# A change to a kernel

A Trainium2 kernel in raw Bass. Each change is traced through the code before it is run; then its result is given, and at the end why.

## The inputs

From the reference program:

~~~python
kernel_name = 'mk_rec_standalone_d1_rec_r8_0d486d'
~~~

The reference program's inputs, by name, type and shape:

~~~text
r_cont_features: float32 [1024, 20]
r_item_id: int32 [1024]
r_past_interactions: int32 [1024, 10]
r_price_rank: int32 [1024]
r_city: int32 [1024]
r_last_item: int32 [1024]
r_impression_index: int32 [1024]
r_past_interactions_sess: int32 [1024, 30]
r_past_actions_sess: int32 [1024, 30]
r_last_click_item: int32 [1024]
r_last_click_impression: int32 [1024]
r_last_interact_index: int32 [1024]
r_neighbor_prices: float32 [1024, 25]
r_city_platform: int32 [1024]
L0_rec_mask: bool [1024, 10]
L0_rec_emb_item: float32 [62500, 128]
L0_rec_emb_price: float32 [30, 128]
L0_rec_emb_city: float32 [6250, 128]
L0_rec_emb_imp: float32 [30, 128]
L0_rec_emb_act: float32 [10, 128]
L0_rec_emb_cp: float32 [7500, 128]
L0_rec_gru_wih0: float32 [2, 192, 256]
L0_rec_gru_whh0: float32 [2, 192, 64]
L0_rec_gru_bih0: float32 [2, 192]
L0_rec_gru_bhh0: float32 [2, 192]
L0_rec_gru_wih1: float32 [2, 192, 128]
L0_rec_gru_whh1: float32 [2, 192, 64]
L0_rec_gru_bih1: float32 [2, 192]
L0_rec_gru_bhh1: float32 [2, 192]
L0_rec_bn_g: float32 [1920]
L0_rec_bn_b: float32 [1920]
L0_rec_w1: float32 [1852, 1920]
L0_rec_b1: float32 [1852]
L0_rec_w2: float32 [256, 1920]
L0_rec_b2: float32 [256]
L0_rec_wout: float32 [256]
L0_rec_bout: float32 []
~~~

## The kernel

This version passes the check below. Parts that the changes do not touch are left out, as marked.

~~~python
from contextlib import ExitStack
import concourse.bass as bass
from concourse import mybir
ALU = mybir.AluOpType
ACT = mybir.ActivationFunctionType
F32 = mybir.dt.float32
BF16 = mybir.dt.bfloat16
I32 = mybir.dt.int32
U32 = mybir.dt.uint32
P = 128
H = 64
T = 30
B = 1024
BT = B // P
C = 2
CW = B // C
PAIRS = T // 2
PEEL = 1
NPAST = 10
FT = 15
MT = 15
H1 = 1852
N2 = 256
EPS = 1e-5
V_ITEM, V_CITY, V_CP, V_PRICE, V_IMP, V_ACT = 62500, 6250, 7500, 30, 30, 10
SMALL = T + 4
G_ITEM, G_LAST, G_LCI, G_CITY, G_CP, G_POOL = range(6)
# ... lines 28 to 30 left out
N_CONT, N_NEIGH = 20, 25
def rec_kernel(nc, d, out):
    xT_dram = nc.dram_tensor("session_x_T", (T, P, B), F32, kind="Internal").ap()
    h0_dram = nc.dram_tensor("layer0_h_T", (T, P, B), F32, kind="Internal").ap()
    small_dram = nc.dram_tensor("small_ids", (SMALL, B), BF16, kind="Internal").ap()
    ctx = ExitStack()
    with ctx:
        def sb(name, shape, dt=F32):
            return ctx.enter_context(nc.sbuf_tensor(name, shape, dt))
        def sem(name):
            return ctx.enter_context(nc.semaphore(name))
# ... lines 42 to 57 left out
        bn2 = sb("bn2", [P, 2, MT + 1])
        b1 = sb("b1", [P, MT])
        b2 = sb("b2", [P, 2])
        wout = sb("wout", [P, 2])
        bout = sb("bout", [1, 1])
        prime = sb("prime", [1, 12])
        NCOL = T + NPAST + 5
        ids = sb("ids", [P, NCOL * BT], I32)
        ids_ok = sb("ids_ok", [P, NCOL * BT], I32)
        ids_now = sb("ids_now", [P, 2, 2 * BT], I32)
        h = sb("h", [P, C, CW])
        r = sb("r", [P, C, CW])
        z = sb("z", [P, C, CW])
        n = sb("n", [P, C, CW])
        onehot = sb("onehot", [64, 2, B], BF16)
        act_rows = sb("act_rows", [64, 2, B], BF16)
        XH = sb("XH", [P, FT, B])
        E = sb("E", [P, 6, BT, P])
        work = sb("work", [P, MT * B])
        w1r = sb("w1r", [P, 2, FT, P])
        other = sb("other", [P, B])
        mv1 = sb("mv1", [P, FT, 2])
        mv2 = sb("mv2", [P, MT + 1, 2])
        st = sb("st", [P, MT + 1, 2, 6])
        std = sb("std", [P, MT + 1])
        ac = sb("ac", [P, 2, MT + 1])
        tmp = sb("tmp", [P, MT + 1])
        xs = work[:, 0:4 * B].rearrange("p (par f b) -> p par f b", par=2, f=2)
        xe = work[:, 4 * B:8 * B].rearrange("p (par f b) -> p par f b", par=2, f=2)
        ring = work[:, 8 * B:12 * B].rearrange("p (par f t e) -> p par f t e", par=2, f=2, t=BT)
        t_buf = work[:, 12 * B:13 * B].rearrange("p (c b) -> p c b", c=C)
        zh = work[:, 13 * B:14 * B].rearrange("p (c b) -> p c b", c=C)
        h1 = work[:].rearrange("p (m b) -> p m b", m=MT)
        small_i = w1r[0:SMALL, 0, 0:8, :].rearrange("p a b -> p (a b)").bitcast(I32)
        small_f = XH[0:SMALL, 0, :]
        small_g = XH[0:SMALL, 1, :]
# ... lines 94 to 98 left out
        emb_part = XH[0:30, 10, 0:3 * P].bitcast(BF16).rearrange("p (k e n) -> p k e n", k=3, e=2)
        feat_rows = XH[0:90, 6:8, :].rearrange("p a b -> p (a b)").bitcast(BF16).rearrange("p (k b) -> p k b", k=4)
        feat_oh = XH[0:90, 12:14, :].rearrange("p a b -> p (a b)").bitcast(BF16).rearrange("p (k b) -> p k b", k=4)
        eflat = E[:].rearrange("p s t e -> p (s t e)")
        w2s = eflat[:, 0:16 * N2].rearrange("p (k n) -> p k n", k=16)
        h2 = eflat[:, 16 * N2:16 * N2 + 2 * B].rearrange("p (m b) -> p m b", m=2)
        sq = work[:, 0:B]
        srow = work[0:1, B:4 * B].rearrange("p (k b) -> p k b", k=3)
        s_sb = work[0:1, 4 * B:5 * B]
        y = work[0:1, 0:B]
        ps = ctx.enter_context(nc.psum_tensor("ps", [P, 8, CW], F32))
        ps_r, ps_z, ps_xn = ps[:, 0:2, :], ps[:, 2:4, :], ps[:, 4:6, :]
        ps_hn, ps_t = ps[:, 6, :], ps[:, 7, :]
# ... lines 112 to 126 left out
        s_xd = [sem(f"pair_x_stored{i}") for i in range(2)]
# ... lines 128 to 137 left out
        s_ft, s_fe = sem("feature_product"), sem("feature_evacuated")
        s_frow = sem("feature_rows_loaded")
        s_foh = sem("feature_onehots")
        s_fx = sem("feature_vector_ops")
# ... lines 142 to 145 left out
        s_oth2 = sem("other_sums_placed")
        s_c2 = sem("cont_squared")
        s_sqrt = sem("deviation")
        s_app = sem("features_normalised")
        s_w1 = [sem(f"w1_loaded{i}") for i in range(2)]
        s_m1 = sem("dense1_product")
        s_m1e = sem("dense1_relu")
        s_st = sem("dense1_stats")
        s_w2l = sem("w2_loaded")
        s_w2 = sem("w2_scaled")
        s_m2 = sem("dense2_product")
        s_b2 = sem("dense2_bias")
        s_m2e = sem("dense2_relu")
        s_y = sem("logit")
        s_ye = sem("output_ready")
        s_out = sem("output_stored")
        s_tick_pool, s_tick_sp = sem("tick_pool"), sem("tick_sp")
        N_W = 19
        L1N = 2 * T
        def col(j):
            return ids_ok[:, j * BT:(j + 1) * BT]
        block = ctx.enter_context(nc.Block())
        @block.sync
        def _(sp):
# ... lines 170 to 172 left out
            for dst, src in ((ident[:], d["ident"]), (cmp_act[:], d["cmp_act"]), (cmp_emb[:], d["cmp_emb"]),
# ... lines 174 to 176 left out
                             (bn1[:], d["bn1"]), (bn2[:], d["bn2"]), (b1[:], d["b1"]), (b2[:], d["b2"])):
                sp.dma_start(dst, src).then_inc(s_pre_w, 16)
            sp.wait_ge(s_dve, 1)
            for l in range(2):
# ... lines 181 to 190 left out
            def load_x(S, par):
                sp.dma_start(xs[:, par, 0, :], xT_dram[S]).then_inc(s_xs[par], 16)
                sp.dma_start(xs[:, par, 1, :], xT_dram[T - 1 - S]).then_inc(s_xs[par], 16)
            def load_actions(S, par):
                sp.dma_start(act_rows[0:32, par, :], small_dram[S].partition_broadcast(32)).then_inc(s_ar[par], 16)
                sp.dma_start(act_rows[32:64, par, :], small_dram[T - 1 - S].partition_broadcast(32)).then_inc(s_ar[par], 16)
            def load1(S, par):
                sp.dma_start(xs[:, par, 0, :], h0_dram[S]).then_inc(s_xs[par], 16)
                sp.dma_start(xs[:, par, 1, :], h0_dram[T - 1 - S]).then_inc(s_xs[par], 16)
            def store_h(S):
                for c in range(C):
                    sp.wait_ge(s_h, 2 * S + c + 3)
                    sp.dma_start(h0_dram[S, 0:H, c * CW:(c + 1) * CW], h[0:H, c, :]).then_inc(s_hs[c], 16)
                    sp.dma_start(h0_dram[T - 1 - S, H:P, c * CW:(c + 1) * CW], h[H:P, c, :]).then_inc(s_hs[c], 16)
            sp.wait_ge(s_small, 16)
            load_actions(0, 0)
            sp.wait_ge(s_xd[0], 33)
            load_x(0, 0)
            with sp.Fori(0, (T // 2 - PEEL) // 2) as i:
                for u in range(2):
                    S = i * 2 + u
# ... lines 212 to 215 left out
                    store_h(S)
                    sp.wait_ge(s_xd[(u + 1) % 2], (i + (u + 1) // 2) * 32 + 33)
                    load_x(S + 1, (u + 1) % 2)
            sp.wait_ge(s_xd[0], 32 * 8 + 1)
            sp.wait_ge(s_xd[1], 32 * 7 + 1)
            with sp.Fori((T // 2 - PEEL) // 2, T // 2 - 1) as i:
                for u in range(2):
                    S = i * 2 + u
# ... lines 224 to 239 left out
            with sp.Fori(0, T // 2 - 1) as i:
                for u in range(2):
                    S = i * 2 + u
# ... lines 243 to 248 left out
            sp.wait_ge(s_c2, 1)
            sp.dma_start(other[R_CONT:R_CONT + N_CONT, :], d["cont_T"]).then_inc(s_oth, 16)
            sp.dma_start(other[R_NEIGH:R_NEIGH + N_NEIGH, :], d["neigh_T"]).then_inc(s_oth, 16)
            sp.dma_start(wout[:], d["wout"]).then_inc(s_oth, 16)
            sp.dma_start(bout[:], d["bout"]).then_inc(s_oth, 16)
            for m in range(2):
                sp.dma_start(w1r[:, m], d["w1"][m]).then_inc(s_w1[m], 16)
            sp.wait_ge(s_sum, 2)
            for k, row in enumerate((R_SUM2, R_SQ, R_SECOND)):
                sp.dma_start(other[row:row + 1, :], srow[:, k, :]).then_inc(s_oth2, 16)
            sp.wait_ge(s_ft, 6)
            sp.dma_start(w2s, d["w2"]).then_inc(s_w2l, 16)
            with sp.Fori(1, MT // 2) as i:
                for u in range(2):
                    m = i * 2 + u
                    sp.wait_ge(s_m1, m * 2 - 2)
                    sp.dma_start(w1r[:, u], d["w1"][m]).then_inc(s_w1[u], 16)
            sp.wait_ge(s_m1, 2 * (MT - 1) - 2)
            sp.dma_start(w1r[:, 0], d["w1"][MT - 1]).then_inc(s_w1[0], 16)
            sp.wait_ge(s_ye, 1)
            sp.dma_start(out, y).then_inc(s_out, 16)
            sp.wait_ge(s_out, 16)
        @block.gpsimd
        def _(pool):
            pool.wait_ge(s_idok, 3)
            def gather(dst, idx, table, done):
                pool.indirect_dma_start(dst, None, table,
                                        bass.IndirectOffsetOnAxis(ap=idx.bitcast(U32), axis=0)).then_inc(done, 16)
            def gather_pair(j, par, first=False):
                nc.gpsimd.tensor_copy(ids_now[:, par, :], ids_ok[:, bass.ds(j * (2 * BT), 2 * BT)]).then_inc(s_now, 1)
                pool.wait_ge(s_now, j + 1)
                pool.sem_inc(s_tick_pool, 1)
                for f in range(2):
                    for b in range(BT):
                        gather(ring[:, par, f, b, :], ids_now[:, par, f * BT + b:f * BT + b + 1], d["emb_item"],
                               s_gath[par])
            gather_pair(0, 0)
            gather_pair(1, 1)
            with pool.Fori(1, PAIRS // 2) as i:
                for u in range(2):
                    j = i * 2 + u
                    pool.wait_ge(s_t, (j - 1) * 4)
                    gather_pair(j, u)
            pool.wait_ge(s_t, (PAIRS - 2) * 4)
            gather_pair(PAIRS - 1, 0)
            at = T + NPAST
            for slot, table in ((G_ITEM, "emb_item"), (G_LAST, "emb_item"), (G_LCI, "emb_item"),
                                (G_CITY, "emb_city"), (G_CP, "emb_cp")):
                for b in range(BT):
                    gather(E[:, slot, b, :], col(at + slot)[:, b:b + 1], d[table], s_fgath)
            for b in range(BT):
                gather(E[:, G_POOL, b, :], col(T)[:, b:b + 1], d["emb_item"], s_fring)
            pool.wait_ge(s_t, PAIRS * 4)
            with pool.Fori(1, NPAST) as k:
                pool.wait_ge(s_fpool, k)
                nc.gpsimd.tensor_copy(ids_now[:, 1, 0:BT], ids_ok[:, bass.ds((k + T) * BT, BT)]).then_inc(s_fnow, 1)
                pool.wait_ge(s_fnow, k)
                pool.sem_inc(s_tick_pool, 1)
                for b in range(BT):
                    gather(ring[:, 1, 0, b, :], ids_now[:, 1, b:b + 1], d["emb_item"], s_fring)
        @block.tensor
        def _(pe):
            pe.wait_ge(s_pre_w, 16 * N_W)
            pe.wait_ge(s_dve, 5)
            nc.tensor.matmul(ps_hn[0:V_ACT, 0:384], act_T[:], wa[:].rearrange("p f g n -> p (f g n)"),
                             start=True, stop=True).then_inc(s_tabps, 1)
            def transpose_quarter(q, par, w_gath, w_ev):
                if q == 0:
                    pe.wait_ge(s_gath[par], w_gath)
                pe.wait_ge(s_ev, w_ev)
                f, half = q // 2, q % 2
                for k in range(4):
                    last = nc.tensor.transpose(ps_t[:, k * P:(k + 1) * P], ring[:, par, f, 4 * half + k, :], ident[:])
                last.then_inc(s_t, 1)
# ... lines 323 to 335 left out
            def h_product(l, c, N):
                pe.wait_ge(s_h, N + 1 + 2 * l)
                nc.tensor.matmul(ps_r[:, c, :], wh[l][:, 0, :], h[:, c, :], start=False, stop=True,
                                 skip_group_check=True).then_inc(s_pr, 1)
                pe.wait_ge(s_t1, N + 1)
                nc.tensor.matmul(ps_hn, wh[l][:, 2, :], h[:, c, :], start=True, stop=True).then_inc(s_phn, 1)
                nc.tensor.matmul(ps_z[:, c, :], wh[l][:, 1, :], h[:, c, :], start=False, stop=True,
                                 skip_group_check=True).then_inc(s_pz, 1)
# ... lines 344 to 347 left out
            with pe.Fori(0, (T // 2 - PEEL) // 2) as i:
                for u in range(2):
                    S = i * 2 + u
# ... lines 351 to 362 left out
            with pe.Fori((T // 2 - PEEL) // 2, T // 2) as i:
                for u in range(2):
                    S = i * 2 + u
# ... lines 366 to 370 left out
            with pe.Fori(T // 2, T) as i:
                for u in range(2):
                    S = i * 2 + u
                    pe.wait_ge(s_xs[u], (i + 1) * 32)
                    for c in range(C):
                        x_product(1, c, u, S * 2 + c)
                        h_product(1, c, S * 2 + c)
            pe.wait_ge(s_fgath, 16 * BT * 5)
            pe.wait_ge(s_fpool, NPAST)
            pe.wait_ge(s_max, 2 * T + 2)
            for k, (slot, x) in enumerate(FEATURES):
# ... lines 382 to 384 left out
                for half in range(2):
# ... lines 386 to 389 left out
                    else:
                        if k == 6:
                            pe.wait_ge(s_foh, 1)
                        last = nc.tensor.matmul(bank, emb_tab[:, slot, :], feat_oh[:, k - 6, half * CW:(half + 1) * CW],
                                                start=True, stop=True)
                last.then_inc(s_ft, 1)
            pe.wait_ge(s_fe, 10)
            for k in range(6):
# ... lines 398 to 403 left out
                    last = nc.tensor.matmul(ps[0:1, 2 + half, :], ones[:], sq[:, half * CW:(half + 1) * CW],
                                            start=(k == 0), stop=(k == 5))
                last.then_inc(s_sqp, 1)
            pe.wait_ge(s_app, 2)
            def dense1(m, par, w_w1):
                pe.wait_ge(s_w1[par], w_w1)
                for half in range(2):
                    bank = ps[:, 4 + 2 * par + half, :]
                    for k in range(FT):
                        last = nc.tensor.matmul(bank, w1r[:, par, k, :], XH[:, k, half * CW:(half + 1) * CW],
                                                start=(k == 0), stop=(k == FT - 1))
                    last.then_inc(s_m1, 1)
            dense1(0, 0, 16)
            dense1(1, 1, 16)
            with pe.Fori(1, MT // 2) as i:
                for u in range(2):
                    pe.wait_ge(s_m1e, (i * 2 + u - 1) * 2)
                    dense1(i * 2 + u, u, (i + 1) * 16)
            pe.wait_ge(s_m1e, (MT - 2) * 2)
            dense1(MT - 1, 0, 16 * (MT // 2 + 1))
            pe.wait_ge(s_w2, 1)
            for m in range(2):
                for k in range(MT + 1):
                    last = nc.tensor.matmul(ps[:, m, 0:1], w2s[:, k, m * P:(m + 1) * P], std[:, k:k + 1],
                                            start=(k == 0), stop=(k == MT))
            last.then_inc(s_b2, 1)
            pe.wait_ge(s_w2, 2)
            for m in range(2):
                for half in range(2):
                    for k in range(MT + 1):
                        rhs = h1[:, k, half * CW:(half + 1) * CW] if k < MT else other[:, half * CW:(half + 1) * CW]
                        last = nc.tensor.matmul(ps[:, 4 + 2 * m + half, :], w2s[:, k, m * P:(m + 1) * P], rhs,
                                                start=(k == 0), stop=(k == MT))
                    last.then_inc(s_m2, 1)
            pe.wait_ge(s_m2e, 4)
            for half in range(2):
                for m in range(2):
                    last = nc.tensor.matmul(ps[0:1, 2 + half, :], wout[:, m:m + 1], h2[:, m, half * CW:(half + 1) * CW],
                                            start=(m == 0), stop=(m == 1))
            last.then_inc(s_y, 1)
        @block.scalar
        def _(act):
            act.wait_ge(s_pre_w, 16 * N_W)
            act.wait_ge(s_dve, 5)
            def evacuate(j, q, par):
                act.wait_ge(s_t, j * 4 + q + 1)
                nc.scalar.activation(xe[:, par, q // 2, (q % 2) * CW:(q % 2 + 1) * CW], ps_t, ACT.Copy).then_inc(s_ev, 1)
            def store_pair(j, par):
                act.wait_ge(s_ev, j * 4 + 5)
                act.dma_start(xT_dram[j], xe[:, par, 0, :]).then_inc(s_xd[par], 16)
                act.dma_start(xT_dram[T - 1 - j], xe[:, par, 1, :]).then_inc(s_xd[par], 16)
            def gates(l, c, N):
                act.wait_ge(s_pr, N + 1)
                nc.scalar.activation(r[:, c, :], ps_r[:, c, :], ACT.Sigmoid, bias=brz[:, l, 0:1]).then_inc(s_r, 1)
                act.wait_ge(s_pz, N + 1)
                nc.scalar.activation(z[:, c, :], ps_z[:, c, :], ACT.Sigmoid, bias=brz[:, l, 1:2]).then_inc(s_z, 1)
            def new(l, c, N):
                act.wait_ge(s_t2, N + 1)
                nc.scalar.activation(n[:, c, :], t_buf[:, c, :], ACT.Tanh, bias=bih[:, l, 2:3]).then_inc(s_n, 1)
            for j in range(PEEL):
                for q in range(4):
                    evacuate(j, q, j % 2)
                store_pair(j, j % 2)
            with act.Fori(0, (T // 2 - PEEL) // 2) as i:
                for u in range(2):
                    S = i * 2 + u
                    j, jp = S + PEEL, (u + PEEL) % 2
                    act.wait_ge(s_xd[jp], (i + (u + PEEL) // 2) * 32 + 1)
                    evacuate(j, 0, jp)
                    gates(0, 0, S * 2)
# ... lines 474 to 486 left out
            for k, (slot, x) in enumerate(FEATURES):
                act.wait_ge(s_ft, k + 1)
                bk = 2 * (k % 4)
                nc.scalar.activation(XH[:, x, :], ps[:, bk:bk + 2, :].rearrange("p a b -> p (a b)"), ACT.Copy)\
                    .then_inc(s_fe, 1)
            act.wait_ge(s_fe, 10)
            for k in range(6):
                if k:
                    act.wait_ge(s_sqp, k)
                nc.scalar.activation(sq, XH[:, k, :], ACT.Square).then_inc(s_sq, 1)
            act.wait_ge(s_oth, 64)
            nc.scalar.activation(other[R_CONT2:R_CONT2 + N_CONT, :], other[R_CONT:R_CONT + N_CONT, :], ACT.Square)\
                .then_inc(s_c2, 1)
            act.wait_ge(s_fx, 6)
            nc.scalar.activation(tmp[:, 0:FT], tmp[:, 0:FT], ACT.Sqrt).then_inc(s_sqrt, 1)
            act.wait_ge(s_fx, 10)
            for k in range(1, FT, 2):
                last = nc.scalar.activation(XH[:, k, :], XH[:, k, :], ACT.Identity, bias=std[:, k:k + 1],
                                            scale=ac[:, 0, k:k + 1])
            last.then_inc(s_app, 1)
            def relu1(m, par):
                for half in range(2):
                    act.wait_ge(s_m1, m * 2 + half + 1)
                    nc.scalar.activation(h1[:, m, half * CW:(half + 1) * CW], ps[:, 4 + 2 * par + half, :], ACT.Relu,
                                         bias=b1[:, bass.ds(m, 1)]).then_inc(s_m1e, 1)
            act.wait_ge(s_oth2, 48)
            with act.Fori(0, MT // 2) as i:
                for u in range(2):
                    relu1(i * 2 + u, u)
            relu1(MT - 1, 0)
            act.wait_ge(s_fx, 13)
            nc.scalar.activation(tmp[:], tmp[:], ACT.Sqrt).then_inc(s_sqrt, 1)
            act.wait_ge(s_fx, 18)
            for m in range(2):
                for half in range(2):
                    act.wait_ge(s_m2, 2 * m + half + 1)
                    nc.scalar.activation(h2[:, m, half * CW:(half + 1) * CW], ps[:, 4 + 2 * m + half, :], ACT.Relu,
                                         bias=tmp[:, m:m + 1]).then_inc(s_m2e, 1)
            act.wait_ge(s_y, 1)
            nc.scalar.activation(y, ps[0:1, 2:4, :].rearrange("p a b -> p (a b)"), ACT.Sigmoid, bias=bout[:])\
                .then_inc(s_ye, 1)
        @block.vector
        def _(dve):
            V = nc.vector
# ... lines 531 to 535 left out
            V.memset(h[:], 0.0).then_inc(s_h, 2)
            V.memset(prime[:, 0:1], 0.0).then_inc(s_zc, 2)
            V.memset(prime[:, 1:2], 0.0).then_inc(s_t1, 1)
            V.memset(prime[:, 2:3], 0.0).then_inc(s_ev, 1)
            for c in range(C):
                V.memset(prime[:, 6 + c:7 + c], 0.0).then_inc(s_hs[c], 1)
                V.memset(prime[:, 8 + c:9 + c], 0.0).then_inc(s_xd[c], 1)
            V.memset(prime[:, 5:6], 0.0).then_inc(s_fpool, 1)
            V.memset(prime[:, 3:4], 0.0).then_inc(s_px, 2)
            V.memset(XH[:, X_SESS, :], -3.0e38).then_inc(s_max, 2)
            dve.wait_ge(s_ids, 48)
            n_item = (T + NPAST + 3) * BT
            ranges = ((0, n_item, V_ITEM), (n_item, n_item + BT, V_CITY), (n_item + BT, n_item + 2 * BT, V_CP))
            for a, b, v in ranges:
                last = V.tensor_scalar(ids_neg[:, a:b], ids[:, a:b], 0.0, float(v), ALU.is_lt, ALU.mult)
            V.tensor_scalar(small_f, small_i, 0.0, small_lim[:, 0:1], ALU.is_lt, ALU.mult).then_inc(s_idok, 1)
            dve.wait_ge(s_idok, 1)
            V.tensor_tensor(ids_neg, ids[:], ids_neg, ALU.add)
            V.tensor_tensor(small_g, small_i, small_f, ALU.add).then_inc(s_idok, 1)
            dve.wait_ge(s_idok, 2)
            for a, b, v in ranges:
# ... lines 557 to 559 left out
            dve.wait_ge(s_pre_w, 16 * N_W)
            V.tensor_tensor(brz[:], bih[:], bhh[:], ALU.add).then_inc(s_dve, 4)
            dve.wait_ge(s_tabps, 1)
            count = [5]
            def link(ins):
                ins.then_inc(s_dve, 1)
                count[0] += 1
                dve.wait_ge(s_dve, count[0])
            for parts, rest, src in ((part, part_rest, ps_hn[0:V_ACT, 0:384]), (emb_part, emb_rest, emb_s[:])):
# ... lines 569 to 572 left out
                link(V.tensor_copy(parts[:, 2], rest[:, 1]))
            V.memset(prime[:, 4:5], 0.0).then_inc(s_tabps, 1)
            def build_onehot(S, par, w_rows):
                dve.wait_ge(s_ar[par], w_rows)
                dve.wait_ge(s_px, S * 2)
                V.tensor_scalar(onehot[:, par, :], act_rows[:, par, :], cmp_act[:], None, ALU.is_equal).then_inc(s_oh, 1)
            def cell(l, c, N, w_store):
                dve.wait_ge(s_r, N + 1)
# ... lines 581 to 583 left out
                dve.wait_ge(s_t1, N + 2)
                V.tensor_tensor(t_buf[:, c, :], t_buf[:, c, :], ps_xn[:, c, :], ALU.add).then_inc(s_t2, 1)
                dve.wait_ge(s_z, N + 1)
                V.tensor_tensor(zh[:, c, :], z[:, c, :], h[:, c, :], ALU.mult).then_inc(s_zh, 1)
                dve.wait_ge(s_zh, N + 1)
                V.tensor_scalar(z[:, c, :], z[:, c, :], -1.0, 1.0, ALU.mult, ALU.add).then_inc(s_zc, 1)
# ... lines 590 to 597 left out
            with dve.Fori(0, T // 2 - 1) as i:
                for u in range(2):
                    S = i * 2 + u
# ... lines 601 to 611 left out
            def cell_max(c, N):
                cell(1, c, N, None)
                dve.wait_ge(s_h, N + 5)
                dve.wait_ge(s_max, N - (2 * T - 2))
                V.tensor_tensor(XH[:, X_SESS, c * CW:(c + 1) * CW], XH[:, X_SESS, c * CW:(c + 1) * CW],
                                h[:, c, :], ALU.max).then_inc(s_max, 1)
# ... lines 618 to 624 left out
            with dve.Fori(T // 2 + NPAST - 1, T) as i:
                for u in range(2):
                    for c in range(C):
                        cell_max(c, i * 4 + 2 * u + c)
            V.memset(other[:], 0.0).then_inc(s_c2, 1)
            dve.wait_ge(s_frow, 64)
            V.tensor_scalar(feat_oh[:, :, :], feat_rows[:, :, :], cmp_emb[:], None, ALU.is_equal).then_inc(s_foh, 1)
            dve.wait_ge(s_fe, 10)
            dve.wait_ge(s_foh, 1)
            for o, a, b in ((X_INTER, X_ITEM, X_POOL), (X_ILAST, X_ITEM, X_LAST), (X_ILC, X_ITEM, X_LCI),
                            (X_IMPL, X_IMP, X_LII)):
                last = V.tensor_tensor(XH[:, o, :], XH[:, a, :], XH[:, b, :], ALU.mult)
            last.then_inc(s_fx, 1)
            dve.wait_ge(s_sqp, 6)
            V.tensor_copy(s_sb, ps[0:1, 0:2, :].rearrange("p a b -> p (a b)"))
            V.tensor_copy(srow[:, 1, :], ps[0:1, 2:4, :].rearrange("p a b -> p (a b)")).then_inc(s_sum, 1)
            dve.wait_ge(s_sum, 1)
            V.tensor_tensor(srow[:, 0, :], s_sb, s_sb, ALU.mult).then_inc(s_fx, 1)
            dve.wait_ge(s_fx, 2)
            V.tensor_tensor(srow[:, 2, :], srow[:, 0, :], srow[:, 1, :], ALU.subtract).then_inc(s_fx, 1)
            dve.wait_ge(s_fx, 3)
            V.tensor_scalar(srow[:, 2, :], srow[:, 2, :], 0.5, None, ALU.mult).then_inc(s_sum, 1)
            def stats(src, k):
                for half in range(2):
                    last = V.bn_stats(st[:, k, half, :], src[:, half * CW:(half + 1) * CW])
                return last
            def fold(mv, bn, count, w):
                V.tensor_scalar(tmp[:, 0:count], mv[:, 0:count, 1], EPS, None, ALU.add).then_inc(s_fx, 1)
                dve.wait_ge(s_sqrt, 1 if w == 6 else 2)
                V.reciprocal(std[:, 0:count], tmp[:, 0:count]).then_inc(s_fx, 1)
                dve.wait_ge(s_fx, w + 1)
                V.tensor_tensor(ac[:, 0, 0:count], std[:, 0:count], bn[:, 0, 0:count], ALU.mult).then_inc(s_fx, 1)
                dve.wait_ge(s_fx, w + 2)
                V.tensor_tensor(ac[:, 1, 0:count], ac[:, 0, 0:count], mv[:, 0:count, 0], ALU.mult).then_inc(s_fx, 1)
                dve.wait_ge(s_fx, w + 3)
                V.tensor_tensor(std[:, 0:count], bn[:, 1, 0:count], ac[:, 1, 0:count], ALU.subtract).then_inc(s_fx, 1)
            for k in range(FT):
                last = stats(XH[:, k, :], k)
            last.then_inc(s_fx, 1)
            dve.wait_ge(s_fx, 4)
            for k in range(FT):
                last = V.bn_aggr(mv1[:, k, :], st[:, k, :, :].rearrange("p a b -> p (a b)"))
            last.then_inc(s_fx, 1)
            dve.wait_ge(s_fx, 5)
            fold(mv1, bn1, FT, 6)
            dve.wait_ge(s_fx, 10)
            for k in range(0, FT, 2):
                last = V.tensor_scalar(XH[:, k, :], XH[:, k, :], ac[:, 0, k:k + 1], std[:, k:k + 1], ALU.mult, ALU.add)
            last.then_inc(s_app, 1)
            dve.wait_ge(s_oth2, 48)
            dve.wait_ge(s_c2, 2)
            stats(other, MT)
            with dve.Fori(0, MT) as m:
                for half in range(2):
                    dve.wait_ge(s_m1e, m * 2 + half + 1)
                    V.bn_stats(st[:, m, half, :], h1[:, m, half * CW:(half + 1) * CW]).then_inc(s_st, 1)
            dve.wait_ge(s_st, 2 * MT)
            dve.wait_ge(s_app, 2)
            V.memset(prime[:, 6:7], 0.0).then_inc(s_fx, 1)
            dve.wait_ge(s_fx, 11)
            for k in range(MT + 1):
                last = V.bn_aggr(mv2[:, k, :], st[:, k, :, :].rearrange("p a b -> p (a b)"))
            last.then_inc(s_fx, 1)
            dve.wait_ge(s_fx, 12)
            fold(mv2, bn2, MT + 1, 13)
            dve.wait_ge(s_fx, 17)
            V.memset(prime[:, 7:8], 0.0).then_inc(s_w2, 1)
            dve.wait_ge(s_b2, 1)
            V.tensor_tensor(tmp[:, 0:2], ps[:, 0:2, 0], b2[:], ALU.add).then_inc(s_fx, 1)
            for k in range(MT + 1):
                last = V.tensor_scalar(w2s[:, k, :], w2s[:, k, :], ac[:, 0, k:k + 1], None, ALU.mult)
            last.then_inc(s_w2, 1)
FEATURES = ((G_ITEM, X_ITEM), (G_POOL, X_POOL), (G_LAST, X_LAST), (G_LCI, X_LCI), (G_CITY, X_CITY), (G_CP, X_CP),
            (0, X_PRICE), (1, X_IMP), (1, X_LCIMP), (1, X_LII))
def kernel(**a):
# ... lines 700 to 704 left out
    def w(name):
        return v["L0_rec_" + name]
    def tiles(x):
        x = x.reshape(B, -1)
        return x.reshape(BT, P, -1).transpose(1, 2, 0)
    sess = v["r_past_interactions_sess"]
    order = [t for j in range(PAIRS) for t in (j, T - 1 - j)]
    cols = [tiles(sess[:, order]), tiles(v["r_past_interactions"])]
# ... lines 713 to 718 left out
    def wih(x):
        return x.transpose(2, 0, 1).reshape(x.shape[2], 2, 3, H)
    def gates(x0, x1):
        return np.stack([x.reshape(2, 3, H).transpose(0, 2, 1).reshape(P, 3) for x in (x0, x1)], axis=1)
    def other(x, axis):
        x = np.moveaxis(x, axis, 0)
        res = np.zeros((MT * P + P,) + x.shape[1:], x.dtype)
        res[0:H1] = x[N_CONT:N_CONT + H1]
        o = MT * P
        e = N_CONT + H1
        res[o + R_CONT:o + R_CONT + N_CONT] = x[0:N_CONT]
        for k, dst in enumerate((R_SUM2, R_SQ, R_SECOND)):
            res[o + dst] = x[e + k]
        res[o + R_CONT2:o + R_CONT2 + N_CONT] = x[e + 3:e + 3 + N_CONT]
        res[o + R_NEIGH:o + R_NEIGH + N_NEIGH] = x[e + 3 + N_CONT:]
        return res
    w1 = np.zeros((MT * P, FT * P), np.float32)
    w1[0:H1] = w("w1")
    b1 = np.zeros((MT * P,), np.float32)
    b1[0:H1] = w("b1")
    arrays = {
# ... lines 740 to 756 left out
        "emb_cp": w("emb_cp"),
        "bn1": np.stack([w("bn_g"), w("bn_b")]).reshape(2, FT, P).transpose(2, 0, 1),
        "bn2": np.stack([other(w("bn_g"), 0), other(w("bn_b"), 0)]).reshape(2, MT + 1, P).transpose(2, 0, 1),
        "w1": w1.reshape(MT, P, FT, P).transpose(0, 3, 2, 1),
        "b1": b1.reshape(MT, P).T,
        "w2": other(w("w2"), 1).reshape(MT + 1, P, N2).transpose(1, 0, 2),
        "b2": w("b2").reshape(2, P).T,
# ... lines 764 to 770 left out
    aps = {k: nc.dram_tensor("in_" + k, x.shape, mybir.dt.from_np(x.dtype), kind="ExternalInput").ap()
           for k, x in arrays.items()}
    out = nc.dram_tensor("out", (1, B), F32, kind="ExternalOutput").ap()
# ... lines 774 to 777 left out
~~~

## The check

Each version is built for the chip and then run in the instruction-level simulator with its race detector on. The run must end, and the outputs must be finite and agree with the reference within bounds. A version can fail by a data race, a semaphore race, a deadlock, NaN or inf, wrong values, a read of memory that it has not written, or a refusal by the build. The simulator fills memory that was never written with NaN and refuses most reads of bytes that still belong to an earlier tile. The race detector takes semaphore waits and drains, with what follows from them, as order. Queue order serves between TensorE's matmuls and transposes, except in the row-tile case below; on another engine it does not order a compute instruction's write after an earlier compute instruction's read, whatever the distance. It also counts as data races, when nothing orders them, two engines on one PSUM bank and 32-partition quadrant, reads included; two matmuls from different row tiles of one tiling mode into one bank and quadrant; and two Pool instructions in which different Q7 cores both read or both write the same 16 partitions, the cores being counted from each operand's start partition. A wait on an engine's compute instruction covers its earlier compute instructions. Most reads of SBUF or PSUM bytes last written under another tensor's name are refused, padding included.

## Change 1, to the kernel above

~~~diff
--- before.py
+++ after.py
@@ -4,6 +4,7 @@
 ALU = mybir.AluOpType
 ACT = mybir.ActivationFunctionType
 F32 = mybir.dt.float32
+F32R = mybir.dt.float32r
 BF16 = mybir.dt.bfloat16
 I32 = mybir.dt.int32
 U32 = mybir.dt.uint32
@@ -15,7 +16,7 @@
 C = 2
 CW = B // C
 PAIRS = T // 2
-PEEL = 1
+PEEL = 3
 NPAST = 10
 FT = 15
 MT = 15
@@ -65,29 +66,40 @@
         ids = sb("ids", [P, NCOL * BT], I32)
         ids_ok = sb("ids_ok", [P, NCOL * BT], I32)
         ids_now = sb("ids_now", [P, 2, 2 * BT], I32)
-        h = sb("h", [P, C, CW])
-        r = sb("r", [P, C, CW])
-        z = sb("z", [P, C, CW])
-        n = sb("n", [P, C, CW])
-        onehot = sb("onehot", [64, 2, B], BF16)
-        act_rows = sb("act_rows", [64, 2, B], BF16)
-        XH = sb("XH", [P, FT, B])
-        E = sb("E", [P, 6, BT, P])
-        work = sb("work", [P, MT * B])
-        w1r = sb("w1r", [P, 2, FT, P])
         other = sb("other", [P, B])
         mv1 = sb("mv1", [P, FT, 2])
-        mv2 = sb("mv2", [P, MT + 1, 2])
-        st = sb("st", [P, MT + 1, 2, 6])
-        std = sb("std", [P, MT + 1])
-        ac = sb("ac", [P, 2, MT + 1])
-        tmp = sb("tmp", [P, MT + 1])
+        st = sb("st", [P, FT, 2, 6])
+        std = sb("std", [P, FT])
+        ac = sb("ac", [P, 2, FT])
+        tmp = sb("tmp", [P, FT])
+        st2 = sb("st2", [P, 2, 2, 6])
+        mv2 = sb("mv2", [P, 2, 2])
+        fold2 = sb("fold2", [P, 2, 5])
+        w2r = sb("w2r", [P, 3, N2])
+        w1r = sb("w1r", [P, 2, FT, P])
+        with nc.sbuf_tensor("XH", [P, FT, B], F32) as XH:
+            pass
+        x_lo = sb("x_lo", [P, FT, B], F32R)
+        with ExitStack() as gru:
+            def gb(name, shape, dt=F32):
+                return gru.enter_context(nc.sbuf_tensor(name, shape, dt))
+            h = gb("h", [P, C, CW])
+            r = gb("r", [P, C, CW])
+            z = gb("z", [P, C, CW])
+            n = gb("n", [P, C, CW])
+            onehot = gb("onehot", [64, 2, B], BF16)
+            act_rows = gb("act_rows", [64, 2, B], BF16)
+            E = gb("E", [P, 6, BT, P])
+            work = gb("work", [P, 14 * B])
+        x_hi = sb("x_hi", [P, FT, B], F32R)
+        h1 = sb("h1", [P, 2, B])
+        w_hi = sb("w_hi", [P, 2, FT, P], F32R)
+        w_lo = sb("w_lo", [P, 2, FT, P], F32R)
         xs = work[:, 0:4 * B].rearrange("p (par f b) -> p par f b", par=2, f=2)
         xe = work[:, 4 * B:8 * B].rearrange("p (par f b) -> p par f b", par=2, f=2)
         ring = work[:, 8 * B:12 * B].rearrange("p (par f t e) -> p par f t e", par=2, f=2, t=BT)
         t_buf = work[:, 12 * B:13 * B].rearrange("p (c b) -> p c b", c=C)
         zh = work[:, 13 * B:14 * B].rearrange("p (c b) -> p c b", c=C)
-        h1 = work[:].rearrange("p (m b) -> p m b", m=MT)
         small_i = w1r[0:SMALL, 0, 0:8, :].rearrange("p a b -> p (a b)").bitcast(I32)
         small_f = XH[0:SMALL, 0, :]
         small_g = XH[0:SMALL, 1, :]
@@ -99,13 +111,11 @@
         emb_part = XH[0:30, 10, 0:3 * P].bitcast(BF16).rearrange("p (k e n) -> p k e n", k=3, e=2)
         feat_rows = XH[0:90, 6:8, :].rearrange("p a b -> p (a b)").bitcast(BF16).rearrange("p (k b) -> p k b", k=4)
         feat_oh = XH[0:90, 12:14, :].rearrange("p a b -> p (a b)").bitcast(BF16).rearrange("p (k b) -> p k b", k=4)
-        eflat = E[:].rearrange("p s t e -> p (s t e)")
-        w2s = eflat[:, 0:16 * N2].rearrange("p (k n) -> p k n", k=16)
-        h2 = eflat[:, 16 * N2:16 * N2 + 2 * B].rearrange("p (m b) -> p m b", m=2)
         sq = work[:, 0:B]
         srow = work[0:1, B:4 * B].rearrange("p (k b) -> p k b", k=3)
         s_sb = work[0:1, 4 * B:5 * B]
-        y = work[0:1, 0:B]
+        h2 = h1
+        y = other[0:1, :]
         ps = ctx.enter_context(nc.psum_tensor("ps", [P, 8, CW], F32))
         ps_r, ps_z, ps_xn = ps[:, 0:2, :], ps[:, 2:4, :], ps[:, 4:6, :]
         ps_hn, ps_t = ps[:, 6, :], ps[:, 7, :]
@@ -148,13 +158,15 @@
         s_sqrt = sem("deviation")
         s_app = sem("features_normalised")
         s_w1 = [sem(f"w1_loaded{i}") for i in range(2)]
+        s_hi, s_lo = sem("w1_high_part"), sem("w1_low_part")
+        s_xhi = sem("x_high_part")
         s_m1 = sem("dense1_product")
         s_m1e = sem("dense1_relu")
-        s_st = sem("dense1_stats")
-        s_w2l = sem("w2_loaded")
-        s_w2 = sem("w2_scaled")
+        s_bn = sem("second_norm_step")
+        s_dev = sem("second_deviation")
+        s_norm = sem("tile_normalised")
+        s_w2 = [sem(f"w2_loaded{i}") for i in range(3)]
         s_m2 = sem("dense2_product")
-        s_b2 = sem("dense2_bias")
         s_m2e = sem("dense2_relu")
         s_y = sem("logit")
         s_ye = sem("output_ready")
@@ -256,15 +268,22 @@
             sp.wait_ge(s_sum, 2)
             for k, row in enumerate((R_SUM2, R_SQ, R_SECOND)):
                 sp.dma_start(other[row:row + 1, :], srow[:, k, :]).then_inc(s_oth2, 16)
-            sp.wait_ge(s_ft, 6)
-            sp.dma_start(w2s, d["w2"]).then_inc(s_w2l, 16)
-            with sp.Fori(1, MT // 2) as i:
+            sp.dma_start(w2r[:, 2], d["w2"][:, MT]).then_inc(s_w2[2], 16)
+            for m in range(2):
+                sp.dma_start(w2r[:, m], d["w2"][:, m]).then_inc(s_w2[m], 16)
+            with sp.Fori(0, MT // 2) as i:
                 for u in range(2):
                     m = i * 2 + u
-                    sp.wait_ge(s_m1, m * 2 - 2)
-                    sp.dma_start(w1r[:, u], d["w1"][m]).then_inc(s_w1[u], 16)
-            sp.wait_ge(s_m1, 2 * (MT - 1) - 2)
-            sp.dma_start(w1r[:, 0], d["w1"][MT - 1]).then_inc(s_w1[0], 16)
+                    if u == 0:
+                        sp.wait_ge(s_lo, m + 1)
+                        sp.dma_start(w1r[:, u], d["w1"][m + 2]).then_inc(s_w1[u], 16)
+                        sp.wait_ge(s_m2, m + 2)
+                        sp.dma_start(w2r[:, u], d["w2"][:, m + 2]).then_inc(s_w2[u], 16)
+                    else:
+                        sp.wait_ge(s_lo, m + 1)
+                        sp.dma_start(w1r[:, u], d["w1"][m + 2]).then_inc(s_w1[u], 16)
+                        sp.wait_ge(s_m2, m + 2)
+                        sp.dma_start(w2r[:, u], d["w2"][:, m + 2]).then_inc(s_w2[u], 16)
             sp.wait_ge(s_ye, 1)
             sp.dma_start(out, y).then_inc(s_out, 16)
             sp.wait_ge(s_out, 16)
@@ -404,41 +423,41 @@
                     last = nc.tensor.matmul(ps[0:1, 2 + half, :], ones[:], sq[:, half * CW:(half + 1) * CW],
                                             start=(k == 0), stop=(k == 5))
                 last.then_inc(s_sqp, 1)
-            pe.wait_ge(s_app, 2)
-            def dense1(m, par, w_w1):
-                pe.wait_ge(s_w1[par], w_w1)
+            def dense1(m, par, w_m1e):
+                pe.wait_ge(s_lo, m + 1)
+                pe.wait_ge(s_m1e, w_m1e)
                 for half in range(2):
                     bank = ps[:, 4 + 2 * par + half, :]
+                    cols = slice(half * CW, (half + 1) * CW)
                     for k in range(FT):
-                        last = nc.tensor.matmul(bank, w1r[:, par, k, :], XH[:, k, half * CW:(half + 1) * CW],
-                                                start=(k == 0), stop=(k == FT - 1))
+                        if isinstance(m, int) and m == 0 and half == 0:
+                            pe.wait_ge(s_app, k + 1)
+                        nc.tensor.matmul(bank, w_lo[:, par, k, :], x_hi[:, k, cols], start=(k == 0), stop=False)
+                        nc.tensor.matmul(bank, w_hi[:, par, k, :], x_lo[:, k, cols], start=False, stop=False)
+                        last = nc.tensor.matmul(bank, w_hi[:, par, k, :], x_hi[:, k, cols], start=False,
+                                                stop=(k == FT - 1))
                     last.then_inc(s_m1, 1)
-            dense1(0, 0, 16)
-            dense1(1, 1, 16)
-            with pe.Fori(1, MT // 2) as i:
-                for u in range(2):
-                    pe.wait_ge(s_m1e, (i * 2 + u - 1) * 2)
-                    dense1(i * 2 + u, u, (i + 1) * 16)
-            pe.wait_ge(s_m1e, (MT - 2) * 2)
-            dense1(MT - 1, 0, 16 * (MT // 2 + 1))
-            pe.wait_ge(s_w2, 1)
-            for m in range(2):
-                for k in range(MT + 1):
-                    last = nc.tensor.matmul(ps[:, m, 0:1], w2s[:, k, m * P:(m + 1) * P], std[:, k:k + 1],
-                                            start=(k == 0), stop=(k == MT))
-            last.then_inc(s_b2, 1)
-            pe.wait_ge(s_w2, 2)
-            for m in range(2):
-                for half in range(2):
-                    for k in range(MT + 1):
-                        rhs = h1[:, k, half * CW:(half + 1) * CW] if k < MT else other[:, half * CW:(half + 1) * CW]
-                        last = nc.tensor.matmul(ps[:, 4 + 2 * m + half, :], w2s[:, k, m * P:(m + 1) * P], rhs,
-                                                start=(k == 0), stop=(k == MT))
-                    last.then_inc(s_m2, 1)
+            def dense2(w_norm, slot, w_w2, rhs, start=False, stop=False):
+                pe.wait_ge(s_norm, w_norm)
+                pe.wait_ge(s_w2[slot], w_w2)
+                for m2 in range(2):
+                    for half in range(2):
+                        last = nc.tensor.matmul(ps[:, 2 * m2 + half, :], w2r[:, slot, m2 * P:(m2 + 1) * P],
+                                                rhs[:, half * CW:(half + 1) * CW], start=start, stop=stop,
+                                                skip_group_check=True)
+                last.then_inc(s_m2, 1)
+            dense1(0, 0, 2)
+            dense2(1, 2, 16, other, start=True)
+            with pe.Fori(0, MT // 2) as i:
+                for u in range(2):
+                    m = i * 2 + u
+                    dense1(m + 1, 1 - u, m * 2 + 2)
+                    dense2(m + 2, u, (i + 1) * 16, h1[:, u, :])
+            dense2(MT + 1, 0, 16 * (MT // 2 + 1), h1[:, 0, :], stop=True)
             pe.wait_ge(s_m2e, 4)
             for half in range(2):
                 for m in range(2):
-                    last = nc.tensor.matmul(ps[0:1, 2 + half, :], wout[:, m:m + 1], h2[:, m, half * CW:(half + 1) * CW],
+                    last = nc.tensor.matmul(ps[0:1, 4 + half, :], wout[:, m:m + 1], h2[:, m, half * CW:(half + 1) * CW],
                                             start=(m == 0), stop=(m == 1))
             last.then_inc(s_y, 1)
         @block.scalar
@@ -461,6 +480,8 @@
                 act.wait_ge(s_t2, N + 1)
                 nc.scalar.activation(n[:, c, :], t_buf[:, c, :], ACT.Tanh, bias=bih[:, l, 2:3]).then_inc(s_n, 1)
             for j in range(PEEL):
+                if j >= 2:
+                    act.wait_ge(s_xd[j % 2], 32 * (j // 2) + 1)
                 for q in range(4):
                     evacuate(j, q, j % 2)
                 store_pair(j, j % 2)
@@ -500,30 +521,43 @@
             act.wait_ge(s_fx, 6)
             nc.scalar.activation(tmp[:, 0:FT], tmp[:, 0:FT], ACT.Sqrt).then_inc(s_sqrt, 1)
             act.wait_ge(s_fx, 10)
-            for k in range(1, FT, 2):
-                last = nc.scalar.activation(XH[:, k, :], XH[:, k, :], ACT.Identity, bias=std[:, k:k + 1],
-                                            scale=ac[:, 0, k:k + 1])
-            last.then_inc(s_app, 1)
+            act.wait_ge(s_oth2, 48)
+            def split_hi(m, par, w_w1, w_m1):
+                act.wait_ge(s_w1[par], w_w1)
+                if w_m1 is not None:
+                    act.wait_ge(s_m1, w_m1)
+                nc.scalar.activation(w_hi[:, par], w1r[:, par], ACT.Copy).then_inc(s_hi, 1)
+            split_hi(0, 0, 16, None)
+            for k in range(FT):
+                nc.scalar.activation(XH[:, k, :], XH[:, k, :], ACT.Identity, bias=std[:, k:k + 1],
+                                     scale=ac[:, 0, k:k + 1]).then_inc(s_xhi, 1)
+                act.wait_ge(s_xhi, 2 * k + 1)
+                nc.scalar.activation(x_hi[:, k, :], XH[:, k, :], ACT.Copy).then_inc(s_xhi, 1)
+            split_hi(1, 1, 16, None)
+            def deviation(par, w_bn):
+                act.wait_ge(s_bn, w_bn)
+                nc.scalar.activation(fold2[:, par, 0:1], fold2[:, par, 0:1], ACT.Sqrt).then_inc(s_dev, 1)
             def relu1(m, par):
+                act.wait_ge(s_m2, m)
                 for half in range(2):
                     act.wait_ge(s_m1, m * 2 + half + 1)
-                    nc.scalar.activation(h1[:, m, half * CW:(half + 1) * CW], ps[:, 4 + 2 * par + half, :], ACT.Relu,
+                    nc.scalar.activation(h1[:, par, half * CW:(half + 1) * CW], ps[:, 4 + 2 * par + half, :], ACT.Relu,
                                          bias=b1[:, bass.ds(m, 1)]).then_inc(s_m1e, 1)
-            act.wait_ge(s_oth2, 48)
+                deviation(par, m * 7 + 10)
+            deviation(0, 3)
             with act.Fori(0, MT // 2) as i:
                 for u in range(2):
-                    relu1(i * 2 + u, u)
+                    m = i * 2 + u
+                    relu1(m, u)
+                    split_hi(m + 2, u, (i + 2) * 16, m * 2 + 2)
             relu1(MT - 1, 0)
-            act.wait_ge(s_fx, 13)
-            nc.scalar.activation(tmp[:], tmp[:], ACT.Sqrt).then_inc(s_sqrt, 1)
-            act.wait_ge(s_fx, 18)
+            act.wait_ge(s_m2, MT + 1)
             for m in range(2):
                 for half in range(2):
-                    act.wait_ge(s_m2, 2 * m + half + 1)
-                    nc.scalar.activation(h2[:, m, half * CW:(half + 1) * CW], ps[:, 4 + 2 * m + half, :], ACT.Relu,
-                                         bias=tmp[:, m:m + 1]).then_inc(s_m2e, 1)
+                    nc.scalar.activation(h2[:, m, half * CW:(half + 1) * CW], ps[:, 2 * m + half, :], ACT.Relu,
+                                         bias=b2[:, m:m + 1]).then_inc(s_m2e, 1)
             act.wait_ge(s_y, 1)
-            nc.scalar.activation(y, ps[0:1, 2:4, :].rearrange("p a b -> p (a b)"), ACT.Sigmoid, bias=bout[:])\
+            nc.scalar.activation(y, ps[0:1, 4:6, :].rearrange("p a b -> p (a b)"), ACT.Sigmoid, bias=bout[:])\
                 .then_inc(s_ye, 1)
         @block.vector
         def _(dve):
@@ -539,6 +573,7 @@
             V.memset(prime[:, 2:3], 0.0).then_inc(s_ev, 1)
             for c in range(C):
                 V.memset(prime[:, 6 + c:7 + c], 0.0).then_inc(s_hs[c], 1)
+                V.memset(prime[:, 10 + c:11 + c], 0.0).then_inc(s_m1e, 1)
                 V.memset(prime[:, 8 + c:9 + c], 0.0).then_inc(s_xd[c], 1)
             V.memset(prime[:, 5:6], 0.0).then_inc(s_fpool, 1)
             V.memset(prime[:, 3:4], 0.0).then_inc(s_px, 2)
@@ -667,33 +702,45 @@
             last.then_inc(s_fx, 1)
             dve.wait_ge(s_fx, 5)
             fold(mv1, bn1, FT, 6)
-            dve.wait_ge(s_fx, 10)
-            for k in range(0, FT, 2):
-                last = V.tensor_scalar(XH[:, k, :], XH[:, k, :], ac[:, 0, k:k + 1], std[:, k:k + 1], ALU.mult, ALU.add)
-            last.then_inc(s_app, 1)
+            def split_lo(m, par, w_m1):
+                if w_m1 is not None:
+                    dve.wait_ge(s_m1, w_m1)
+                dve.wait_ge(s_hi, m + 1)
+                V.tensor_tensor(w_lo[:, par], w1r[:, par], w_hi[:, par], ALU.subtract).then_inc(s_lo, 1)
+            def normalise(par, m, src, col, at):
+                for half in range(2):
+                    if m is not None:
+                        dve.wait_ge(s_m1e, m * 2 + half + 3)
+                    last = V.bn_stats(st2[:, par, half, :], src[:, half * CW:(half + 1) * CW])
+                last.then_inc(s_bn, 1)
+                dve.wait_ge(s_bn, at + 1)
+                V.bn_aggr(mv2[:, par, :], st2[:, par].rearrange("p a b -> p (a b)")).then_inc(s_bn, 1)
+                dve.wait_ge(s_bn, at + 2)
+                V.tensor_scalar(fold2[:, par, 0:1], mv2[:, par, 1:2], EPS, None, ALU.add).then_inc(s_bn, 1)
+                dve.wait_ge(s_dev, 1 if m is None else m + 2)
+                V.reciprocal(fold2[:, par, 1:2], fold2[:, par, 0:1]).then_inc(s_bn, 1)
+                dve.wait_ge(s_bn, at + 4)
+                V.tensor_tensor(fold2[:, par, 2:3], fold2[:, par, 1:2], bn2[:, 0, col], ALU.mult).then_inc(s_bn, 1)
+                dve.wait_ge(s_bn, at + 5)
+                V.tensor_tensor(fold2[:, par, 3:4], fold2[:, par, 2:3], mv2[:, par, 0:1], ALU.mult).then_inc(s_bn, 1)
+                dve.wait_ge(s_bn, at + 6)
+                V.tensor_tensor(fold2[:, par, 4:5], bn2[:, 1, col], fold2[:, par, 3:4], ALU.subtract).then_inc(s_bn, 1)
+                dve.wait_ge(s_bn, at + 7)
+                V.tensor_scalar(src, src, fold2[:, par, 2:3], fold2[:, par, 4:5], ALU.mult, ALU.add).then_inc(s_norm, 1)
             dve.wait_ge(s_oth2, 48)
+            split_lo(0, 0, None)
+            for k in range(FT):
+                dve.wait_ge(s_xhi, 2 * k + 2)
+                V.tensor_tensor(x_lo[:, k, :], XH[:, k, :], x_hi[:, k, :], ALU.subtract).then_inc(s_app, 1)
+            split_lo(1, 1, None)
             dve.wait_ge(s_c2, 2)
-            stats(other, MT)
-            with dve.Fori(0, MT) as m:
-                for half in range(2):
-                    dve.wait_ge(s_m1e, m * 2 + half + 1)
-                    V.bn_stats(st[:, m, half, :], h1[:, m, half * CW:(half + 1) * CW]).then_inc(s_st, 1)
-            dve.wait_ge(s_st, 2 * MT)
-            dve.wait_ge(s_app, 2)
-            V.memset(prime[:, 6:7], 0.0).then_inc(s_fx, 1)
-            dve.wait_ge(s_fx, 11)
-            for k in range(MT + 1):
-                last = V.bn_aggr(mv2[:, k, :], st[:, k, :, :].rearrange("p a b -> p (a b)"))
-            last.then_inc(s_fx, 1)
-            dve.wait_ge(s_fx, 12)
-            fold(mv2, bn2, MT + 1, 13)
-            dve.wait_ge(s_fx, 17)
-            V.memset(prime[:, 7:8], 0.0).then_inc(s_w2, 1)
-            dve.wait_ge(s_b2, 1)
-            V.tensor_tensor(tmp[:, 0:2], ps[:, 0:2, 0], b2[:], ALU.add).then_inc(s_fx, 1)
-            for k in range(MT + 1):
-                last = V.tensor_scalar(w2s[:, k, :], w2s[:, k, :], ac[:, 0, k:k + 1], None, ALU.mult)
-            last.then_inc(s_w2, 1)
+            normalise(0, None, other[:], slice(MT, MT + 1), 0)
+            with dve.Fori(0, MT // 2) as i:
+                for u in range(2):
+                    m = i * 2 + u
+                    normalise(u, m, h1[:, u, :], bass.ds(m, 1), m * 7 + 7)
+                    split_lo(m + 2, u, m * 2 + 2)
+            normalise(0, MT - 1, h1[:, 0, :], slice(MT - 1, MT), 7 * MT)
 FEATURES = ((G_ITEM, X_ITEM), (G_POOL, X_POOL), (G_LAST, X_LAST), (G_LCI, X_LCI), (G_CITY, X_CITY), (G_CP, X_CP),
             (0, X_PRICE), (1, X_IMP), (1, X_LCIMP), (1, X_LII))
 def kernel(**a):
@@ -732,7 +779,7 @@
         res[o + R_CONT2:o + R_CONT2 + N_CONT] = x[e + 3:e + 3 + N_CONT]
         res[o + R_NEIGH:o + R_NEIGH + N_NEIGH] = x[e + 3 + N_CONT:]
         return res
-    w1 = np.zeros((MT * P, FT * P), np.float32)
+    w1 = np.zeros(((MT + 1) * P, FT * P), np.float32)
     w1[0:H1] = w("w1")
     b1 = np.zeros((MT * P,), np.float32)
     b1[0:H1] = w("b1")
@@ -757,7 +804,7 @@
         "emb_cp": w("emb_cp"),
         "bn1": np.stack([w("bn_g"), w("bn_b")]).reshape(2, FT, P).transpose(2, 0, 1),
         "bn2": np.stack([other(w("bn_g"), 0), other(w("bn_b"), 0)]).reshape(2, MT + 1, P).transpose(2, 0, 1),
-        "w1": w1.reshape(MT, P, FT, P).transpose(0, 3, 2, 1),
+        "w1": w1.reshape(MT + 1, P, FT, P).transpose(0, 3, 2, 1),
         "b1": b1.reshape(MT, P).T,
         "w2": other(w("w2"), 1).reshape(MT + 1, P, N2).transpose(1, 0, 2),
         "b2": w("b2").reshape(2, P).T,
~~~

### Trace

1. The diff in order, by hunk.
 - `F32R` is added; `PEEL` goes 1 to 3.
 - SBUF: `XH` is opened and closed, then `x_lo` is allocated; `h`, `r`, `z`, `n`, `onehot`, `act_rows`, `E`, `work` sit in a closed stack under `x_hi`, `h1`, `w_hi`, `w_lo`. `w2r`, `st2`, `fold2` are new.
 - `w2s` goes; `h2 = h1`; `y` is a row of `other`.
 - Semaphores `s_hi`, `s_lo`, `s_xhi`, `s_bn`, `s_dev`, `s_norm`, `s_w2[3]` are added.
 - SP streams `w1` and `w2` tiles. PE runs `dense1` as three float32r products (banks 4-7) and `dense2` as one running accumulation (banks 0-3); the logit moves to banks 4-5.
 - ACT splits, normalises and does relu per tile; DVE primes `s_m1e` by 2 and normalises each tile. `w1` is padded to 16 tiles.

2. PEEL. `(T // 2 - PEEL) // 2` is 6, so the first loops cover S = 0..11 and the next start at S = 12, with no gap. On ACT, j = 2 waits `s_xd[0]` for 33, the prime plus both stores of pair 0. Loop i=0, u=0: j=3, `jp`=1, wait (0+2)... corrected: (0+3)//2 is 1, so the wait is 33, pair 1 stored. u=1: j=4, wait 65, pairs 0 and 2. Last, i=5, u=1: j=14, wait (5+2)*32+1 = 225, pairs 0..12 even. SP at S=11 also waits 225 and loads pair 12, then waits 257 and 225, all 8 and 7 pairs. Stores of one parity are never in flight for two pairs, so no wait can be met by a mixture. Pool's pair 2 needs `s_t` 4, which peeled pair 0 gives. Peel and loop transposes on PE and the ACT tail are partly left out; the printed counts fit.

3. Layout. Does it fit? `work` shrinks by 4 KiB and `w2r` adds 3 KiB. The overlay is 60+8+15+15 = 98 KiB over a closed group of 16+8+24+56 = 104 KiB, and `x_lo` takes exactly `XH`'s size. The total does not grow materially.

4. Can `XH` be read after `x_lo` overwrites it under another name? ACT writes `XH[:, k, :]` (`s_xhi` 2k+1), copies to `x_hi` (2k+2), and DVE waits 2k+2 before `V.tensor_tensor(x_lo[:, k, :], XH[:, k, :], x_hi[:, k, :], ALU.subtract)`. It reads slice k as XH and writes the same bytes at the same element positions. XH slice k has no later reader. PE reads `x_lo` after `s_app` k+1. Every byte was last written under the name read.

5. Who still uses the closed group when `x_hi`, `h1`, `w_hi`, `w_lo` are first written? `x_hi` covers 24 KiB of cell buffers, `E`, and `work` 0..3B (`sq`, part of `srow`). `h1` covers 3B..5B, `w_hi` 5B to 8.75B, `w_lo` to 12.5B. `act.wait_ge(s_oth2, 48)` stands before `split_hi(0, ...)`: the `srow` stores have landed. Behind it stand `s_sum` 2, thus `s_sqp` 6 on PE, thus every PE read of `sq`, `E` and `xs`, and DVE's earlier work on the ring and `h`. `s_sb` was read before `s_fx` 2. DVE writes `w_lo` only after `s_hi` 1. The SP layer loops are partly left out; a load left unconsumed there cannot be judged.

6. First normalisation. ACT waits `s_fx` 10: stats 4, aggr 5, then fold's 6, 7, 8, 9, 10. That covers DVE's reads of XH, and PE's XH reads lie behind `s_sqp`. `st`, `std`, `ac`, `tmp` now hold FT columns and are used only with FT. The removed block's waits (`s_st`, `s_b2`, `s_fx` 11 and up) have no remaining reader.

7. Weight split counts. Tile t gives `s_hi` t+1 and `s_lo` t+1. SP at m waits `s_lo` m+1 before reloading `w1r[:, u]`; that subtract followed ACT's copy, so both readers are done. ACT then waits (i+2)*16: for m=0, 32; for m=13, 128, eight odd tiles 1..15. Tile 15 exists through `MT + 1`. `w_hi` is rewritten after `s_m1` 2m+2, `w_lo` likewise, so PE has finished tile m. `w2[:, 15]` at m=13 is inside 16 entries.

8. `dense1` banks. The prime gives `s_m1e` 2. Tile m+1 waits 2m+2, meaning relus 0..m-1, the earlier user of its two banks. m=13: 28, relus 0..12, tile 14 in slot `1 - u` = 0. Tile 0 writes banks 4-5 after ACT evacuated the features (`s_fe` 10). Can the prime and ACT's increments be confused? ACT's first relu needs `s_m1` 1, produced only after PE passed 2, so no.

9. `dense2`. `other` gives `s_norm` 1 and tile m gives m+2; PE waits 1, m+2, and last 16 for tile 14. `s_w2[0]` last needs 128: eight even loads. SP's reload waits `s_m2` m+2, tile m's product. Banks 0-3 get `start=True` once each with 128 partitions. The Skill's PSUM page says `first_mm` clears the bits of that bank and later products add; nothing else touches 0-3 until ACT's read after `s_m2` 16. DVE's `s_sum` reads precede `s_norm` 1.

10. DVE chain. `other` takes `s_bn` 1..7, tile m takes 7m+8..7m+14. ACT's `deviation` waits 3, then 7m+10: 10 for tile 0, 108 for tile 14, where `at` is 105. `s_dev` is 1, then m+2. Does tile 0 overwrite `fold2[:, 0, 2:3]` while the pass over `other` reads it? `s_norm` is not waited there, but DVE waits `s_bn` 8, on a `bn_stats` issued after that pass, and a wait on a compute instruction covers the engine's earlier compute instructions. Later tiles have the same cover. `mv2` and `st2` are reused after waits on their readers.

11. `h1` reuse. relu m waits `s_m2` m, which is tile m-2's product; m=2 needs 2, tile 0. The `h2` writes wait 16. `y` overwrites row 0 of `other` long after `dense2` read it. The logit takes banks 4-5 after `s_m2e` 4, past relu 14.

12. Cycle? PE order is d1(0), d2(other), d1(1), d2(0), d1(2), d2(1). d1(2) needs `s_lo` 3: DVE after normalise 0, ACT after relu 0, SP's `w1[2]` after `s_lo` 1. d1(3) needs `w1[3]`, behind `s_m2` 2, which d2(0) gives earlier in PE's order. In the middle, m=6: SP loads `w1[8]` after `s_m2` 7 (d2 of tile 5), issued before d1(7). Last, m=13: SP waits `s_m2` 15, tile 13, before the final step. No cycle shows.

13. Operands and values. All `dense1` operands are F32R, written by ACT Copy or a DVE subtract with F32R outputs; moving width is 512, output fp32 in one bank. The Trainium skill does not say how float32r rounds; keeping hi and lo parts with three products drops only lo·lo. `b2` as bias replaces the old shift fold, because the shift is now inside the normalised tiles. Rows of zero gamma give finite zeros.

14. No fault stands. The riskiest access is `x_lo` over `XH`, closed by `dve.wait_ge(s_xhi, 2 * k + 2)` and `pe.wait_ge(s_app, k + 1)`. The remaining risks are float32r handling and left-out layer-loop lines. The forecast is a pass.

Verdict before the run: it passes the check (chance of passing: 80 in 100).

### Result

The version failed with a semaphore race.

~~~text
SemaphoreRace: The program ends on core 0 but no engine of the core is ordered after these semaphore increments. Wait for each on core 0 before the program ends (a plain Pool drain also waits for Pool's own DMAs):
  semaphore $163 w2_loaded1: SP (I-496) (incremented it to 128)
~~~

## Trying a fix

The message names `s_w2[1]`, at 128 after an SP DMA, with no engine ordered after that increment. SP's first load of `w2r[:, 1]` gives 16. The branch `u == 1` of the new loop adds 16 for each of m = 1, 3, ..., 13, so the total is 128, and the last load brings `w2[:, 15]`. On PE, `dense2(m + 2, u, (i + 1) * 16, h1[:, u, :])` with `u == 1` waits at most 7 * 16 = 112. SP itself waits only for `s_ye` and `s_out`. The added line `sp.dma_start(w2r[:, u], d["w2"][:, m + 2])` therefore starts an eighth load that nobody consumes. A repair that keeps the load has to order an engine after it. A wait on SP keeps the loop whole; leaving the load out would need a peeled iteration. Elsewhere, `s_w2[0]` and `s_w1[1]` are waited at 128, and `s_lo` 16 lies behind DVE's `s_norm` 16.

~~~diff
--- before.py
+++ after.py
@@ -285,4 +285,5 @@
                         sp.wait_ge(s_m2, m + 2)
                         sp.dma_start(w2r[:, u], d["w2"][:, m + 2]).then_inc(s_w2[u], 16)
+            sp.wait_ge(s_w2[1], 16 * (MT // 2 + 1))
             sp.wait_ge(s_ye, 1)
             sp.dma_start(out, y).then_inc(s_out, 16)
~~~

`16 * (MT // 2 + 1)` is 128, exactly the eight loads on `s_w2[1]`, so SP ends after the last one. The load itself waits only for `s_m2` 15, which PE gives before its final step, so the wait closes no cycle and takes no space. The message lists one semaphore. What remains is a fault hidden behind this end-of-program report, above all output values under the float32r split, which the failed run did not confirm. Chance of passing: 85 in 100.

The patched version passed the check.

The patched version passed, so the wait closes the race, and the float32r values and the other counts held in that run; it was not run on a chip. The wait cures the fault. It holds back only the output store and gives up no PE work. The unread load could instead be dropped. "SP itself waits only for `s_ye` and `s_out`" holds after the loop; inside it SP also waits for `s_lo` and `s_m2`. So the eighth load stands behind `s_lo` 14 as well as `s_m2` 15; DVE gives both-sided order no new wait there, and no cycle follows, because PE's `dense1` of tile 13 already waited for `s_lo` 14.

## Why change 1 failed

The rule comes from the message: an engine must be ordered after each DMA's semaphore increment before the program ends. A load that nobody reads is not exempt.

Before the change, the odd `s_w1[1]` loads came to seven, 112 in all, and PE's last odd `dense1` waited for exactly that.

The data of the extra load is never read, so it does not affect the output. Whether a DMA still in flight at the end would harm a chip was not run. It is issued after tile 13's `dense2`, with tile 14's `dense2` and the logit products still to come on PE, so harm is unclear.

The trace in hindsight. Step 9 says nothing false here but stops short: "`s_w2[0]` last needs 128: eight even loads." Only the even slot was counted to its end. Step 7 passed over the culprit, "`w2[:, 15]` at m=13 is inside 16 entries", checking the bound and not who consumes the load.

Finding a load for each wait does not show a wait for each load. The weight stream beside it differs: `split_hi(m + 2, u, (i + 2) * 16, m * 2 + 2)` waits for the padded tile too. Step 12 closed the cycle question but did not ask what is outstanding when the program ends.

Step 14's "No fault stands" is therefore false. The risks it named, float32r handling and left-out layer-loop lines, were not the fault, and the patched version passed with both unchanged. The 98 and 104 KiB overlay, the `s_bn` values 108 and 105 and the final `s_norm` 16 recheck.

To carry over. When a rolled loop prefetches a fixed distance ahead, compare each DMA semaphore's final value with the largest wait on it, slot by slot. A last load that nobody consumes must be dropped, or some engine must be ordered after its increment before the program ends. For an increment by an engine's compute instruction, a wait on a later compute instruction of that engine orders the waiter after it too, as `s_norm` 16 does for `s_lo` 16.
